# A change to a kernel

A Trainium2 kernel in raw Bass for eight cores. Each change is traced through the code before it is run; then its result is given, and at the end why.

## The inputs

The reference program's inputs, by name, type and shape, before any split over the cores:

~~~text
L0_attn_x: float32 [4, 8192, 1024]
L0_attn_w_in: float32 [128, 1024]
L0_attn_w_out: float32 [1024, 128]
L0_attn_w_gate: float32 [1024, 1024]
L0_attn_b_gate: float32 [1024]
L0_attn_log_decay: float32 [64]
L0_attn_frequency: float32 [64]
L0_attn_coupling: float32 [4, 16, 16]
L0_attn_w_mlp1: float32 [4096, 1024]
L0_attn_b_mlp1: float32 [4096]
L0_attn_w_mlp2: float32 [1024, 4096]
L0_attn_b_mlp2: float32 [1024]
L0_attn_ln1_g: float32 [1024]
L0_attn_ln1_b: float32 [1024]
L0_attn_ln2_g: float32 [1024]
L0_attn_ln2_b: float32 [1024]
L0_ffn_w_gate: int32 [3072, 1024]
L0_ffn_w_up: int32 [3072, 1024]
L0_ffn_w_down: int32 [1024, 3072]
L1_attn_ln_w: float32 [1024]
L1_attn_ln_b: float32 [1024]
L1_attn_tmk: float32 [1024]
L1_attn_tmv: float32 [1024]
L1_attn_tmr: float32 [1024]
L1_attn_decay_w: float32 [1024]
L1_attn_Wk: float32 [1024, 1024]
L1_attn_Wv: float32 [1024, 1024]
L1_attn_Wr: float32 [1024, 1024]
L1_attn_Wo: float32 [1024, 1024]
L1_ffn_U1: float32 [1024, 256]
L1_ffn_V1: float32 [256, 4096]
L1_ffn_b1: float32 [4096]
L1_ffn_U2: float32 [4096, 256]
L1_ffn_V2: float32 [256, 1024]
L1_ffn_b2: float32 [1024]
~~~

## The kernel

This version passes the check below. Parts that the changes do not touch are left out, as marked.

~~~python
import math
import contextlib
import numpy as np
import concourse.bass as bass
import concourse.mybir as mybir
from concourse.bass_utils import run_bass_kernel_spmd
F32 = mybir.dt.float32
BF16 = mybir.dt.bfloat16
I32 = mybir.dt.int32
AF = mybir.ActivationFunctionType
ALU = mybir.AluOpType
D = 1024
TT = 512
NTILE = 9
TW = TT * NTILE
EPS = 1e-5
C0 = (1.0 + EPS) ** -0.5
SC = 1.0 / 127.0
CH = 64
PI2_HI = float(np.float32(math.pi / 2))
# ... lines 21 to 27 stand in the diff
NCOL = 0
for _n, _w in COLS:
    COL[_n] = NCOL
    NCOL += _w
class Own:
    def __init__(self, e, sem):
        self.e, self.sem, self.n = e, sem, 0
    def mark(self, ins):
        ins.then_inc(self.sem, 1)
        self.n += 1
    def wait(self):
        if self.n:
            self.e.wait_ge(self.sem, self.n)
class Places:
    def __init__(self):
        self.n, self.by, self.count = {}, [], []
        self.m, self.pair, self.prev, self.full = {}, [], [], []
        had = {"act": 0, "dve": 0}
        last = {0: None, 1: None}
        def bank(key, by):
            self.n[key] = len(self.by)
            had[by] += 1
            self.by.append(by)
            self.count.append(had[by])
        def duo(key, pair):
            self.m[key] = len(self.pair)
            self.pair.append(pair)
# ... lines 55 to 62 stand in the diff
        bank(("beta2", 0), "dve")
        for g in range(GA, GB):
            if g:
                turn(g + 1)
            for b in range(4):
                if b == 2:
                    if g == 0:
                        turn(1)
                    if g + 1 < GB:
                        bank(("beta", g + 1), "dve")
                        bank(("beta2", g + 1), "dve")
                bank(("gate", g, b, 0), "act")
                bank(("gate", g, b, 1), "act")
                if g == 0 and b == 0:
                    for f in range(4):
                        bank(("fold", f), "act")
                duo(("down", g, b), b % 2)
        for g in range(GB, GC):
            for i in range(32):
                bank(("up", g, i), "act")
            turn(g + 1)
            for b in range(4):
                duo(("down", g, b), b % 2)
        for g in range(GC, GD):
            for i in range(24):
                bank(("gate", g, i), "act")
                bank(("up", g, i), "dve")
            turn(g + 1)
            for b in range(4):
                duo(("down", g, b), b % 2)
        for g in range(GD, GE):
            if g == GD:
                turn(g + 1)
            for i in range(8):
# ... lines 97 to 106 stand in the diff
                for r in range(2):
# ... lines 108 to 115 stand in the diff
            if g > GE:
                for b in range(4):
                    duo(("down", g - 1, b), (g + 1) % 2)
            duo(("q", g), g % 2)
        for b in range(4):
            duo(("down", GEND - 1, b), b % 2)
def put(nc, name, shape, dtype, at):
    return nc.alloc_sbuf_tensor_at(name, shape, dtype, offset=OFF + at)
class Net:
    def __init__(self):
        nc = self.nc = bass.Bass("TRN2", target_bir_lowering=False)
        self.stack = contextlib.ExitStack()
        self.P = Places()
        d = self.d = {}
        for nm, shape in (("xs", [TW, D]), ("cols", [128, NCOL]), ("eye", [128, 128]),
                          ("bgate", [1, D]), ("bmlp2", [1, D]), ("fb2", [1, D]), ("coup", [128, 256]),
                          ("w_in", [128, 8, 128]), ("w_in2", [128, 8, 128]), ("w_outT", [128, D]),
                          ("w_gate", [128, 8, D]), ("w1", [128, 32, 8, 128]), ("w2", [128, 32, D]),
                          ("wk", [128, 8, 8, 128]), ("wv", [128, 8, 8, 128]), ("wr", [128, 8, D]), ("wo", [128, 8, D]),
                          ("u1", [128, 2, 8, 128]), ("v1", [128, 32, 2, 128]), ("u2", [128, 2, 32, 128]),
                          ("v2", [128, 2, D])):
            d[nm] = nc.dram_tensor(nm, shape, F32, kind="ExternalInput").ap()
        for nm, shape in (("wg", [128, 24, 8, 128]), ("wu", [128, 24, 8, 128]), ("wd", [128, 24, D])):
            d[nm] = nc.dram_tensor(nm, shape, I32, kind="ExternalInput").ap()
        d["out"] = nc.dram_tensor("out", [TW - TT, D], F32, kind="ExternalOutput").ap()
        for nm in ("x1", "s1", "s2", "s3"):
            d[nm] = nc.dram_tensor(nm + "_t", [TW, D], F32, kind="Internal").ap()
        d["z2"] = nc.dram_tensor("z2_t", [TW, D], BF16, kind="Internal").ap()
        self.memory()
        self.semaphores()
    def memory(self):
        nc = self.nc
        K = 2048
        def slots(name, shape, first, dtype=BF16):
            return put(nc, name, shape, dtype, K * first)
        self.w_gate = slots("w_gate", [128, 8, D], 64)
        self.w_in = slots("w_in", [128, 8, 128], 56)
        self.w_in2 = slots("w_in2", [128, 8, 128], 57)
# ... lines 154 to 369 left out
class Sync:
# ... lines 371 to 390 left out
        before = GA + t if g < GC else GB + t if g < GD else GC + t if g < GE else GD + t
# ... lines 392 to 439 left out
    def run(self):
# ... lines 441 to 477 left out
            self.load_res(g, 0)
            self.load_res(g, 1)
            if g == GD - 1:
                for b in range(4):
                    self.load_z(GD + 1, b)
            self.load_res(g, 2)
            self.load_res(g, 3)
        for b in range(4):
            self.load_z(GD + 2, b)
        for b in range(4):
            self.load_res(GD + 1, b)
        for g in range(GD + 1, GE):
            if g + 2 < GE:
                for b in range(4):
                    self.load_z(g + 2, b)
            elif g + 2 == GE:
                for b in range(4):
                    self.load_x(GE, b)
            else:
                e.wait_ge(k.mr, 2 * (g - GD))
                e.dma_start(out=k.fb2[:, :], in_=d["fb2"][0:1, :].broadcast_to([128, D])).then_inc(k.s_fb2, 16)
            if g + 1 < GE:
                for b in range(4):
                    self.load_res(g + 1, b)
            else:
                for b in range(4):
                    self.load_x(GE + 1, b)
        for g in range(GE, GEND):
            if g > GE:
                for b in range(4):
                    self.load_res(g - 1, b)
            if g + 2 < GEND:
                for b in range(4):
                    self.load_x(g + 2, b)
        for b in range(4):
            self.load_res(GEND - 1, b)
        for b in range(4):
            k.stored(e, GEND - 1, b)
# ... lines 516 to 524 stand in the diff
            for cc in range(2):
                for b in range(4):
                    if c == 0 and cc == 0:
                        k.z_done(e, g, b)
                    o = TT * cc + 128 * b
                    f = 128 * (2 * c + cc)
                    ins = e.transpose(ps[:, o:o + 128], k.zb[b][:, f:f + 128], k.ident[:, :])
            ins.then_inc(k.pg, 1)
    def beta(self, g):
        k, e = self.k, self.e
        x = k.xnT(g)
        for nm, w in (("beta", k.w_in), ("beta2", k.w_in2)):
            key = (nm, g)
            k.free(e, key)
            if nm == "beta":
                k.emptied(e, ("t", g, 3))
            for c in range(8):
                ins = e.matmul(k.bank(key)[:, :], w[:, c, :], x[:, c, :], start=(c == 0), stop=(c == 7))
            ins.then_inc(k.pg, 1)
    def fold(self):
        k, e = self.k, self.e
        e.wait_ge(k.s_fold, 80)
        for f in range(4):
            key = ("fold", f)
            k.free(e, key)
            c, o = 128 * (f // 2), TT * (f % 2)
            e.matmul(k.bank(key)[:, :], k.cpl[:, c:c + 128], k.wot[:, o:o + TT], start=True,
                     stop=True).then_inc(k.pg, 1)
    def run_a(self):
        k, e = self.k, self.e
        e.wait_ge(k.tab, 1)
        self.turn(0)
        e.wait_ge(k.wA, 32)
        self.beta(0)
        for g in range(GA, GB):
            x = k.xnT(g)
            if g:
                self.turn(g + 1)
# ... lines 563 to 567 left out
            for b in range(4):
                if b == 2:
                    if g == 0:
                        self.turn(1)
# ... lines 572 to 597 left out
    def run_b(self):
        k, e = self.k, self.e
        for g in range(GB, GC):
# ... lines 601 to 610 left out
            self.turn(g + 1)
# ... lines 612 to 624 left out
    def run_c(self):
        k, e = self.k, self.e
        for g in range(GC, GD):
# ... lines 628 to 634 left out
                    k.free(e, key)
                    for c in range(8):
                        ins = e.matmul(k.bank(key)[:, :], k.cw[:, s, c, :], x[:, c, :], start=(c == 0), stop=(c == 7))
                    ins.then_inc(k.pg, 1)
            self.turn(g + 1)
            k.emptied(e, ("up", g, 23))
            for b in range(4):
                key = ("down", g, b)
                k.duo_free(e, key)
                ps = k.duo(key)
                for c in range(24):
                    if g == GC and b == 0 and c % 8 == 0:
                        e.wait_ge(k.s_wd[c // 8], 16)
                    for h in range(2):
                        ins = e.matmul(ps[:, TT * h:TT * h + TT], k.hc[:, c, 128 * b:128 * b + 128],
                                       k.wd[:, c, TT * h:TT * h + TT], start=(c == 0), stop=(c == 23))
                ins.then_inc(k.pd, 1)
    def run_d(self):
        k, e = self.k, self.e
        for g in range(GD, GE):
            mk, mv, mr, sb = k.mixes(g)
            if g == GD:
                self.turn(g + 1)
                e.wait_ge(k.s_wk, 16)
                e.wait_ge(k.s_wv, 16)
            e.wait_ge(k.mk, 2 * (g - GD + 1))
            for i in range(8):
                key = ("k", g, i)
                k.free(e, key)
                for c in range(8):
                    ins = e.matmul(k.bank(key)[:, :], k.wk[:, i, c, :], mk[:, c, :], start=(c == 0), stop=(c == 7))
                ins.then_inc(k.pg, 1)
                if i == 0:
                    e.wait_ge(k.mv, 2 * (g - GD + 1))
                key = ("v", g, i)
                k.free(e, key)
                for c in range(8):
                    ins = e.matmul(k.bank(key)[:, :], k.wv[:, i, c, :], mv[:, c, :], start=(c == 0), stop=(c == 7))
# ... lines 673 to 679 stand in the diff
            e.wait_ge(k.mr, 2 * (g - GD))
            for b in range(4):
                banks = [k.bank(("r", g, b, h)) for h in range(2)]
                for h in range(2):
                    k.free(e, ("r", g, b, h))
                for c in range(8):
                    for h in range(2):
                        ins = e.matmul(banks[h][:, :], mr[:, c, 128 * b:128 * b + 128],
                                       k.wr[:, c, TT * h:TT * h + TT], start=(c == 0), stop=(c == 7))
# ... lines 689 to 694 stand in the diff
                ps = k.duo(key)
                for c in range(8):
                    for h in range(2):
                        ins = e.matmul(ps[:, TT * h:TT * h + TT], sb[:, c, 128 * b:128 * b + 128],
                                       k.wo[:, c, TT * h:TT * h + TT], start=(c == 0), stop=(c == 7))
                ins.then_inc(k.pd, 1)
    def v2(self, g, b):
        k, e = self.k, self.e
        key = ("down", g, b)
        if b == 0:
            e.wait_ge(k.r2, k.P.m["q", g] + 1)
        k.duo_free(e, key)
        ps = k.duo(key)
        for c in range(2):
            for h in range(2):
                ins = e.matmul(ps[:, TT * h:TT * h + TT], k.qb[:, c, 128 * b:128 * b + 128],
                               k.v2[:, c, TT * h:TT * h + TT], start=(c == 0), stop=(c == 1))
        ins.then_inc(k.pd, 1)
    def u2(self, g, j):
        k, e = self.k, self.e
        ps = k.duo(("q", g))
        if j == 0:
            k.duo_free(e, ("q", g))
        k.emptied(e, ("v1", g, j))
        for r in range(2):
            ins = e.matmul(ps[:, TT * r:TT * r + TT], k.u2[:, r, j, :], k.eh[:, j % 8, :],
                           start=(j == 0), stop=(j == 31))
        ins.then_inc(k.pu, 1)
    def rank(self, g):
        k, e = self.k, self.e
        k.emptied(e, ("t", g, 3))
        for r in range(2):
            key = ("p", g, r)
            k.free(e, key)
            for c in range(8):
                ins = e.matmul(k.bank(key)[:, :], k.u1[:, r, c, :], k.xnT0[:, c, :], start=(c == 0), stop=(c == 7))
            ins.then_inc(k.pg, 1)
    def run_e(self):
        k, e = self.k, self.e
        e.wait_ge(k.s_u1, 16)
        self.rank(GE)
        for g in range(GE, GEND):
            k.emptied(e, ("p", g, 1))
            for j in range(32):
                if g == GE and j % 16 == 0:
                    e.wait_ge(k.s_v1[j // 16], 16)
                key = ("v1", g, j)
                k.free(e, key)
                for c in range(2):
                    ins = e.matmul(k.bank(key)[:, :], k.v1[:, j, c, :], k.pb[:, c, :], start=(c == 0), stop=(c == 1))
                ins.then_inc(k.pg, 1)
                if g == GE and j == E_LAG:
# ... lines 747 to 754 stand in the diff
                    self.v2(g - 1, E_V2.index(j))
            if g + 1 < GEND:
                self.rank(g + 1)
            for j in range(32 - E_LAG, 32):
                self.u2(g, j)
        for b in range(4):
            self.v2(GEND - 1, b)
    def run(self):
        self.run_a()
        self.run_b()
        self.run_c()
        self.run_d()
        self.run_e()
class Vector:
    def __init__(self, k, e):
        self.k, self.e, self.own = k, e, Own(e, k.own_dve)
    def st(self, g, b):
        k, e, own = self.k, self.e, self.own
        s = 4 * (g % 3) + b
        x = k.x_of(g, b)
        k.x_loaded(e, g, b)
        own.mark(e.bn_stats(k.p6[:, b, 0, :], x[:, 0:TT]))
        own.mark(e.bn_stats(k.p6[:, b, 1, :], x[:, TT:D]))
        own.wait()
        own.mark(e.bn_aggr(k.pmv[:, s, :], k.p6[:, b, :, :]))
        own.wait()
        if g < GB:
            e.tensor_add(k.pve[:, s, :], k.pmv[:, s, 1:2].broadcast_to([128, 2]), k.ep[:, :]).then_inc(k.vpre, 1)
        else:
            e.tensor_scalar(k.pve[:, s, 0:1], k.pmv[:, s, 1:2], EPS, None, ALU.add).then_inc(k.vpre, 1)
    def nm(self, g, b):
        k, e = self.k, self.e
        s = 4 * (g % 3) + b
        e.wait_ge(k.ppre, k.pre_no(g, b))
        e.tensor_scalar(k.pnm[:, s, :], k.prs[:, s, :], k.pmv[:, s, 0:1], -1.0, ALU.mult, ALU.mult).then_inc(k.nmp, 1)
    def zn(self, g, b):
        k, e = self.k, self.e
        if g < GB:
            self.nm(g, b)
        s = 4 * (g % 3) + b
        e.wait_ge(k.ppre, k.pre_no(g, b))
        if GC + 1 < g < GD:
            e.wait_ge(k.zS[b], 16 * (g - GC - 1))
        if g > 0 and b == 0:
            k.full(e, ("t", g - 1, 3))
        e.tensor_scalar(k.zb[b][:, :], k.x_of(g, b)[:, :], k.pmv[:, s, 0:1], k.prs[:, s, 0:1],
                        ALU.subtract, ALU.mult).then_inc(k.z, 1)
    def pre(self, g):
        self.st(g, 0)
        self.st(g, 1)
        self.zn(g, 0)
        self.st(g, 2)
        self.zn(g, 1)
        self.st(g, 3)
        self.zn(g, 2)
        self.zn(g, 3)
# ... lines 811 to 938 left out
    def run_a(self):
# ... lines 940 to 953 left out
        for g in range(GA, GB):
            n = g + 2
            if n <= GB:
                self.st(n, 0)
                self.st(n, 1)
                self.gp(g, 0)
                self.zn(n, 0)
                self.st(n, 2)
                self.zn(n, 1)
                self.gp(g, 1)
                self.st(n, 3)
                self.zn(n, 2)
                self.eig(g + 1)
                self.zn(n, 3)
# ... lines 968 to 999 left out
    def std(self, g, b):
        k, e, own = self.k, self.e, self.own
        r = k.res_of(g, b)
        e.wait_ge(k.fin, k.fin_no(g, b))
        own.mark(e.bn_stats(k.p6[:, b, 0, :], r[:, 0:TT]))
        own.mark(e.bn_stats(k.p6[:, b, 1, :], r[:, TT:D]))
        own.wait()
        own.mark(e.bn_aggr(k.dmv[:, b, :], k.p6[:, b, :, :]))
        own.wait()
        e.tensor_add(k.dve[:, b, :], k.dmv[:, b, 1:2].broadcast_to([128, 2]), k.ep[:, :]).then_inc(k.vd, 1)
    def nmz(self, g, b):
        k, e = self.k, self.e
        n = 4 * (g - GC) + b
        e.wait_ge(k.pdv, n + 1)
        if g > GC:
            e.wait_ge(k.zd, n - 3)
        e.tensor_scalar(k.dnm[:, b:b + 1], k.drs[:, n, 0:1], k.dmv[:, b, 0:1], -1.0, ALU.mult,
                        ALU.mult).then_inc(k.nmd, 1)
    def run_c(self):
        k = self.k
        for g in range(GC, GD):
            if g > GC:
                self.stp_c(g - 1, 3)
            for i in range(24):
                self.hc(g, i)
                if g > GC:
                    if i == 1:
                        self.post_c(g - 1, 3)
                    if i == 4:
                        self.std(g - 1, 3)
                    if i == 5:
                        self.nmz(g - 1, 3)
                if g + 1 < GD:
                    if i in (8, 11, 14, 17):
                        self.st(g + 1, (i - 8) // 3)
                    if i in (10, 13, 16, 19):
                        self.zn(g + 1, (i - 10) // 3)
# ... lines 1037 to 1040 left out
            for b in range(3):
                if g + 1 == GD and b < 2:
                    for h in range(2):
                        self.mix(GD, "kv"[b], h)
                self.stp_c(g, b)
                self.post_c(g, b)
                self.std(g, b)
                self.nmz(g, b)
# ... lines 1049 to 1065 left out
    def mix(self, g, which, h):
        k, e = self.k, self.e
        out = k.mixes(g)["kvr".index(which)]
        done, scaled = {"k": (k.mk, k.uk), "v": (k.mv, k.uv), "r": (k.mr, k.ur)}[which]
        t = g - GD if which != "r" else g - GD - 1
        e.wait_ge(scaled, 8 * t + 4 * h + 4)
        c = slice(4 * h, 4 * h + 4)
        e.tensor_add(out[:, c, :], out[:, c, :], k.xd[:, c, :]).then_inc(done, 1)
# ... lines 1074 to 1078 left out
        e.tensor_mul(k.kv[i % 2][:, :], k.kf[i % 2][:, :], k.bank(key)[:, :]).then_inc(k.rv, 1)
        cast = 8 * (g - GD - 1) + i - 1
        if cast > 0:
            e.wait_ge(k.ss, cast)
        if i == 0:
            own.wait()
        n = 8 * (g - GD) + i
        e.wait_ge(k.rv, k.P.count[k.P.n[key]])
        e.tensor_tensor_scan(k.ssq[i % 2][:, :], k.dec[:, i:i + 1].broadcast_to([128, TT]), k.kv[i % 2][:, :],
                             k.scol[:, i:i + 1], ALU.mult, ALU.add).then_inc(k.sc, 1)
        e.wait_ge(k.sc, n + 1)
        own.mark(e.tensor_copy(k.scol[:, i:i + 1], k.ssq[i % 2][:, TT - 1:TT]))
    def ro(self, g, b):
        k, e = self.k, self.e
        key = ("down", g, b)
        k.emptied(e, ("r", g, b, 1))
        k.duo_full(e, key)
        r = k.rbuf[b]
        e.tensor_mul(r[:, :], r[:, :], k.duo(key)[:, :]).then_inc(k.r2, 1)
    def y_d(self, g, b):
        k, e = self.k, self.e
        n = 4 * (g - GD) + b
        e.wait_ge(k.r2, k.P.m["down", g, b] + 1)
        k.res_loaded(e, g, b)
        r = k.rbuf[b]
        e.scalar_tensor_tensor(r[:, :], k.res[b][:, :], k.drs[:, n, 1:2], r[:, :], ALU.mult,
                               ALU.add).then_inc(k.ya, 1)
    def stp_d(self, g, b):
        self.e.wait_ge(self.k.ya, 4 * (g - GD - 1) + b + 1)
        self.stp(g, b, self.k.rbuf[b])
    def post_d(self, g, b):
        self.post(g, b, self.k.rbuf[b])
    def run_d(self):
        k, e, own = self.k, self.e, self.own
        g = GD
        self.stp_c(g - 1, 3)
        for i in range(8):
            self.state(g, i)
# ... lines 1117 to 1133 stand in the diff
            n = g + 2
            if g > GD + 1:
# ... lines 1136 to 1141 stand in the diff
                        self.y_d(g - 1, 3)
                    if i == 1:
                        self.stp_d(g - 1, 3)
                    if i == 2:
                        self.post_d(g - 1, 3)
                if i == 3:
                    self.mix(g, "r", 0)
                if i == 5:
                    self.mix(g, "r", 1)
            if n == GE:
                self.st(n, 0)
                self.st(n, 1)
            if g + 1 < GE:
                self.difference(g + 1)
                self.mix(g + 1, "k", 0)
            else:
                self.ev_turn(GE)
            if n == GE:
                self.zn(n, 0)
                self.zn(n, 1)
            self.ro(g, 0)
            self.y_d(g, 0)
            if g + 1 < GE:
                self.mix(g + 1, "k", 1)
            self.stp_d(g, 0)
            if g + 1 < GE:
                self.mix(g + 1, "v", 0)
            self.ro(g, 1)
            self.post_d(g, 0)
            self.y_d(g, 1)
            if g + 1 < GE:
                self.mix(g + 1, "v", 1)
            self.stp_d(g, 1)
            if n == GE:
                self.st(n, 2)
                self.zn(n, 2)
            self.ro(g, 2)
            self.post_d(g, 1)
            self.y_d(g, 2)
            self.stp_d(g, 2)
            if n == GE:
                self.st(n, 3)
                self.zn(n, 3)
    def y_e(self, g, b):
        k, e = self.k, self.e
        key = ("down", g, b)
        k.duo_full(e, key)
        e.tensor_add(k.ye[b][:, :], k.duo(key)[:, :], k.fb2[:, :]).then_inc(k.r2, 1)
        e.wait_ge(k.r2, k.P.m[key] + 1)
        self.stp(g, b, k.ye[b])
    def rank(self, g):
        k, e = self.k, self.e
        for r in range(2):
            key = ("p", g, r)
            k.full(e, key)
            e.tensor_copy(k.pb[:, r, :], k.bank(key)[:, :]).then_inc(k.rv, 1)
    def post_e(self, g, b):
        self.post(g, b, self.k.ye[b])
    def run_e(self):
        k, e, own = self.k, self.e, self.own
        for g in range(GE, GEND):
            n = g + 1
            if g == GE:
                self.ro(g - 1, 3)
                self.rank(g)
                self.y_d(g - 1, 3)
                self.post_d(g - 1, 2)
                self.stp_d(g - 1, 3)
                self.post_d(g - 1, 3)
                e.wait_ge(k.s_fb2, 16)
            more = n < GEND
            if more:
# ... lines 1214 to 1230 stand in the diff
            if more:
                self.ev_turn(n)
            if g > GE:
                self.y_e(g - 1, 3)
                self.post_e(g - 1, 3)
                k.duo_full(e, ("down", g - 1, 3))
            if more:
                self.rank(n)
            key = ("q", g)
            e.wait_ge(k.pu, 32 * (g - GE + 1))
            ps = k.duo(key)
            e.tensor_copy(k.qb[:, :, :].rearrange("p r f -> p (r f)"), ps[:, :]).then_inc(k.r2, 1)
        self.y_e(GEND - 1, 0)
        for b in range(1, 4):
            self.y_e(GEND - 1, b)
            self.post_e(GEND - 1, b - 1)
        self.post_e(GEND - 1, 3)
    def run(self):
        self.run_a()
        self.run_b()
        self.run_c()
        self.run_d()
        self.run_e()
class Scalar:
    def __init__(self, k, e):
        self.k, self.e, self.own = k, e, Own(e, k.own_act)
    def ev_turn(self, g):
        k, e = self.k, self.e
        x = k.xnT(g)
        gain, bias = (k.g1, k.ln1b) if g < GB else (k.gd, k.lnb)
        for c in range(4):
            key = ("t", g, c)
            k.full(e, key)
            if c == 0 and g > GD and g < GE:
                e.wait_ge(k.mk, 2 * (g - GD))
                e.wait_ge(k.mv, 2 * (g - GD))
                if g > GD + 1:
# ... lines 1268 to 1270 left out
            self.own.mark(e.activation(x[:, f, :], ps[:, 0:TT], AF.Identity, bias=bias[:, f:f + 1],
                                       scale=gain[:, f:f + 1]))
            e.activation(x[:, f + 1, :], ps[:, TT:2 * TT], AF.Identity, bias=bias[:, f + 1:f + 2],
                         scale=gain[:, f + 1:f + 2]).then_inc(k.ra, 1)
# ... lines 1275 to 1285 left out
    def fin_block(self, g, b):
        k, e = self.k, self.e
        s = 4 * (g % 2) + b
        if GC <= g < GD:
            e.wait_ge(k.r2, k.P.m["down", g, b] + 1)
        elif g < GC:
            e.wait_ge(k.pst, k.fin_no(g, b))
        else:
            e.wait_ge(k.pst, k.fin_no(g, b) - 36)
        r = k.res_of(g, b)
        e.activation(r[:, :], r[:, :], AF.Identity, bias=k.qnm[:, s:s + 1], scale=1.0).then_inc(k.fin, 1)
        self.store(g, b)
    def z_d(self, g, b):
        k, e = self.k, self.e
        n = 4 * (g - GC) + b
        e.wait_ge(k.nmd, n + 1)
        if b == 0:
            k.full(e, ("t", g + 1, 3))
        z = k.z_of(g, b)
        e.activation(z[:, :], k.res_of(g, b)[:, :], AF.Identity, bias=k.dnm[:, b:b + 1],
                     scale=k.drs[:, n, 0:1]).then_inc(k.zd, 1)
        e.wait_ge(k.zd, n + 1)
        rows = k.d["z2"][128 * n:128 * n + 128, :]
        e.dma_start(out=rows, in_=z[:, :]).then_inc(k.zS[b], 16)
    def fold(self):
        k, e = self.k, self.e
        for f in range(4):
# ... lines 1313 to 1316 left out
            e.activation(w[:, o:o + TT], k.bank(key)[:, :], AF.Copy, bias=0.0, scale=1.0).then_inc(k.ra, 1)
    def run_a(self):
# ... lines 1319 to 1322 left out
        e.activation(k.mag[:, 0:1], k.ld, AF.Sigmoid, bias=0.0, scale=1.0).then_inc(k.trig, 1)
        e.activation(k.dec, k.dw, AF.Sigmoid, bias=0.0, scale=1.0).then_inc(k.trig, 1)
        e.activation(k.sm[:, 0:1], k.fr, AF.Sin, bias=0.0, scale=0.5).then_inc(k.trig, 1)
        e.wait_ge(k.ang, 1)
        e.activation(k.sm[:, 1:2], k.sm[:, 2:3], AF.Sin, bias=0.0, scale=1.0).then_inc(k.trig, 1)
        e.wait_ge(k.drv, 5)
        self.ev_turn(0)
        for g in range(GA, GB):
            if g and g + 1 < GB:
                self.ev_turn(g + 1)
            for b in range(4):
# ... lines 1334 to 1337 left out
                for h in range(2):
                    key = ("gate", g, b, h)
                    k.full(e, key)
                    e.activation(k.gbuf[b % 2][:, TT * h:TT * h + TT], k.bank(key)[:, :], AF.Sigmoid, bias=0.0,
                                 scale=1.0).then_inc(k.ra, 1)
# ... lines 1343 to 1348 left out
                e.activation(x[:, :], x[:, :], AF.Identity, bias=k.pnm[:, s, 1:2],
                             scale=k.prs[:, s, 1:2]).then_inc(k.xl, 1)
    def run_b(self):
        k, e = self.k, self.e
        for g in range(GB, GC):
            for i in range(32):
# ... lines 1355 to 1359 left out
                e.activation(h, k.bank(key)[:, :], AF.Silu, bias=k.b1[:, i:i + 1], scale=1.0).then_inc(k.ra, 1)
                if i == 3 and g > GB:
                    self.fin_block(g - 1, 3)
            for b in range(3):
                self.fin_block(g, b)
    def run_c(self):
        k, e = self.k, self.e
        for g in range(GC, GD):
            for i in range(24):
# ... lines 1369 to 1372 left out
                e.activation(k.sg[i % 2][:, :], k.bank(key)[:, :], AF.Silu, bias=0.0, scale=SC).then_inc(k.ra, 1)
                if i == 3:
                    self.fin_block(g - 1, 3)
                if i == 6 and g > GC:
                    self.z_d(g - 1, 3)
            if g == GD - 1:
                self.ev_turn(GD)
                self.scale(GD, "k", 0, 8)
                self.scale(GD, "v", 0, 8)
            for b in range(3):
                self.fin_block(g, b)
                self.z_d(g, b)
    def scale(self, g, which, c0, c1):
        k, e = self.k, self.e
        out = k.mixes(g)["kvr".index(which)]
        nom, sem = {"k": (k.nomk, k.uk), "v": (k.nomv, k.uv), "r": (k.nomr, k.ur)}[which]
        if c0 == 0:
            e.wait_ge(k.dd, 2 * (g - GD + 1))
        for c in range(c0, c1):
            e.activation(out[:, c, :], k.dif[:, c, :], AF.Copy, bias=0.0, scale=nom[:, c:c + 1]).then_inc(sem, 1)
    def k_out(self, g, i):
        k, e = self.k, self.e
        key = ("k", g, i)
        k.full(e, key)
        if i >= 2:
            k.emptied(e, ("v", g, i - 2))
        elif g > GD:
            k.emptied(e, ("v", g - 1, i + 6))
        e.activation(k.kf[i % 2][:, :], k.bank(key)[:, :], AF.Copy, bias=0.0, scale=1.0).then_inc(k.ra, 1)
    def cast(self, g, i):
        k, e = self.k, self.e
        e.wait_ge(k.sc, 8 * (g - GD) + i + 1)
        e.activation(k.mixes(g)[3][:, i, :], k.ssq[i % 2][:, :], AF.Copy, bias=0.0, scale=1.0).then_inc(k.ss, 1)
    def sig(self, g, b):
        k, e = self.k, self.e
        if g > GD + 1:
            e.wait_ge(k.pst, k.fin_no(g - 1, b) - 36)
        for h in range(2):
            key = ("r", g, b, h)
            k.full(e, key)
            e.activation(k.rbuf[b][:, TT * h:TT * h + TT], k.bank(key)[:, :], AF.Sigmoid, bias=0.0,
                         scale=1.0).then_inc(k.ra, 1)
    def run_d(self):
        g = GD
        self.ev_turn(g + 1)
        for i in range(8):
# ... lines 1419 to 1446 stand in the diff
            self.sig(g, 1)
            if more:
# ... lines 1449 to 1455 stand in the diff
        for g in range(GE, GEND):
            for j in range(32):
                key = ("v1", g, j)
                k.full(e, key)
                m = 32 * (g - GE) + j
                if m >= 8:
                    e.wait_ge(k.pu, m - 7)
# ... lines 1463 to 1470 stand in the diff
                    self.fin_block(g - 1, (j - 14) // 6)
        self.fin_block(GEND - 2, 3)
        for b in range(4):
            self.fin_block(GEND - 1, b)
    def run(self):
        self.run_a()
        self.run_b()
        self.run_c()
        self.run_d()
        self.run_e()
class Pool:
    def __init__(self, k, e):
        self.k, self.e, self.own = k, e, Own(e, k.own_pool)
    def rs(self, g, b):
        k, e = self.k, self.e
        s = 4 * (g % 3) + b
        w = 2 if g < GB else 1
        e.wait_ge(k.vpre, k.pre_no(g, b))
        e.tensor_tensor(k.prs[:, s, 0:w], k.pve[:, s, 0:w], k.half[:, 0:w], ALU.pow).then_inc(k.ppre, 1)
    def rd(self, g, b):
        k, e = self.k, self.e
        n = 4 * (g - GC) + b
        e.wait_ge(k.vd, n + 1)
        e.tensor_tensor(k.drs[:, n, :], k.dve[:, b, :], k.half[:, :], ALU.pow).then_inc(k.pdv, 1)
    def rq(self, g, b):
        k, e = self.k, self.e
        s = 4 * (g % 2) + b
        e.wait_ge(k.vpost, k.fin_no(g, b))
        e.tensor_tensor(k.qrs[:, s:s + 1], k.qve[:, s:s + 1], k.half[:, 0:1], ALU.pow).then_inc(k.ppost, 1)
    def load(self, dst, src, sem):
        self.e.dma_start(out=dst, in_=src).then_inc(sem, 16)
    def add_a(self, g, b):
        k, e = self.k, self.e
        x = k.x_of(g, b)
        e.wait_ge(k.xl, 4 * g + b + 1)
        e.wait_ge(k.r2, k.P.m["down", g, b] + 1)
        e.tensor_add(x[:, :], x[:, :], k.gbuf[b % 2][:, :]).then_inc(k.pa, 1)
# ... lines 1508 to 1563 left out
    def run_b(self):
# ... lines 1565 to 1576 left out
        for g in range(GB, GC):
# ... lines 1578 to 1586 left out
            self.rq(g, 0)
            self.add_b(g, 2)
            self.rq(g, 1)
            self.add_b(g, 3)
            self.rq(g, 2)
            self.rq(g, 3)
    def run_c(self):
# ... lines 1594 to 1597 left out
        for g in range(GC, GD):
            if g > GC:
                self.rq(g - 1, 3)
# ... lines 1601 to 1608 left out
                self.load(k.wk[:, :, :, :], d["wk"][:, :, :, :], k.s_wk)
                k.full(e, ("up", g, 7))
                self.load(k.wv[:, :, :, :], d["wv"][:, :, :, :], k.s_wv)
                k.full(e, ("up", g, 11))
                self.load(k.wr[:, :, :], d["wr"][:, :, :], k.s_wr)
                k.full(e, ("up", g, 15))
                self.load(k.wo[:, :, :], d["wo"][:, :, :], k.s_wo)
            for b in range(3):
                self.rq(g, b)
                self.rd(g, b)
    def run_d(self):
        k, e, d = self.k, self.e, self.k.d
        self.rq(GD - 1, 3)
        self.rd(GD - 1, 3)
        for g in range(GD + 1, GE):
            if g > GD + 1:
                self.rq(g - 1, 3)
            if g + 2 == GE:
                self.rs(GE, 0)
                self.rs(GE, 1)
            if g + 1 == GE:
                k.full(e, ("k", g, 1))
                self.load(k.u1[:, :, :, :], d["u1"][:, :, :, :], k.s_u1)
                k.full(e, ("k", g, 5))
                self.load(k.v1[:, 0:16, :, :], d["v1"][:, 0:16, :, :], k.s_v1[0])
                k.full(e, ("k", g, 7))
                self.load(k.v1[:, 16:32, :, :], d["v1"][:, 16:32, :, :], k.s_v1[1])
                k.full(e, ("v", g, 7))
                self.load(k.u2[:, :, :, :], d["u2"][:, :, :, :], k.s_u2)
                self.load(k.v2[:, :, :], d["v2"][:, :, :], k.s_v2)
            self.rq(g, 0)
            self.rq(g, 1)
            if g + 2 == GE:
                self.rs(GE, 2)
            self.rq(g, 2)
            if g + 2 == GE:
                self.rs(GE, 3)
    def run_e(self):
# ... lines 1647 to 1658 stand in the diff
        self.run_a()
        self.run_b()
        self.run_c()
        self.run_d()
        self.run_e()
def build_fused():
    k = Net()
    blk = k.stack.enter_context(k.nc.Block())
    @blk.tensor
    def _(e):
        Tensor(k, e).run()
    @blk.vector
    def _(e):
        Vector(k, e).run()
    @blk.scalar
    def _(e):
        Scalar(k, e).run()
    @blk.gpsimd
    def _(e):
        Pool(k, e).run()
    @blk.sync
    def _(e):
        Sync(k, e).run()
    k.stack.close()
    return k.nc
def stage_s(W):
    W = np.asarray(W)
    o, i = W.shape[0] // 128, W.shape[1] // 128
    return np.ascontiguousarray(W.reshape(o, 128, i, 128).transpose(3, 0, 2, 1))
def stage_t(W):
    W = np.asarray(W)
    i = W.shape[1] // 128
    return np.ascontiguousarray(W.reshape(W.shape[0], i, 128).transpose(2, 1, 0))
def stage_cols(v):
    return np.ascontiguousarray(np.asarray(v).reshape(-1, 128).T)
_NCS = {}
def _get_nc(name, fn):
    if name not in _NCS:
# ... lines 1697 to 1755 left out
~~~

## The check

Each version is built for the chip and then run in the instruction-level simulator with its race detector on. The run must end, and the outputs must be finite and agree with the reference within bounds. A version can fail by a data race, a semaphore race, a deadlock, NaN or inf, wrong values, a read of memory that it has not written, or a refusal by the build. The simulator fills memory that was never written with NaN and refuses most reads of bytes that still belong to an earlier tile. The race detector takes semaphore waits and drains, with what follows from them, as order. Queue order serves between TensorE's matmuls and transposes, except in the row-tile case below; on another engine it does not order a compute instruction's write after an earlier compute instruction's read, whatever the distance. It also counts as data races, when nothing orders them, two engines on one PSUM bank and 32-partition quadrant, reads included; two matmuls from different row tiles of one tiling mode into one bank and quadrant; and two Pool instructions in which different Q7 cores both read or both write the same 16 partitions, the cores being counted from each operand's start partition. A wait on an engine's compute instruction covers its earlier compute instructions. Most reads of SBUF or PSUM bytes last written under another tensor's name are refused, padding included.

## Change 1, to the kernel above

~~~diff
--- before.py
+++ after.py
@@ -21,7 +21,7 @@
 PI2_LO = math.pi / 2 - PI2_HI
 OFF = 16512
 GA, GB, GC, GD, GE, GEND = 0, 9, 18, 27, 36, 44
-E_TURN, E_LAG, E_V2 = 24, 4, (6, 12, 18, 27)
+E_TURN, E_LAG, E_V2 = (23, 26), 4, (6, 12, 18, 28)
 COLS = (("b1", 32), ("ln1g", 8), ("ln1b", 8), ("ln2g", 8), ("ln2b", 8), ("lnw", 8), ("lnb", 8), ("tmk", 8),
         ("tmv", 8), ("tmr", 8), ("dw", 8), ("fb1", 32), ("flag", 1), ("ld", 1), ("fr", 1))
 COL = {}
@@ -55,8 +55,8 @@
             self.prev.append(last[pair])
             self.full.append(sum(key[0] == "down" for key in self.m))
             last[pair] = self.m[key]
-        def turn(g):
-            for c in range(4):
+        def turn(g, part=0, of=1):
+            for c in range(4 // of * part, 4 // of * (part + 1)):
                 bank(("t", g, c), "act" if g < GB or GD <= g < GE else "dve")
         turn(0)
         bank(("beta", 0), "dve")
@@ -97,10 +97,11 @@
                 bank(("k", g, i), "act")
                 bank(("v", g, i), "dve")
             if g > GD:
-                turn(g + 1)
                 for b in range(4):
                     bank(("r", g, b, 0), "act")
                     bank(("r", g, b, 1), "act")
+                    if b == 0:
+                        turn(g + 1)
                     duo(("down", g, b), b % 2)
         for g in range(GE, GEND):
             if g == GE:
@@ -108,8 +109,8 @@
                     bank(("p", g, r), "dve")
             for j in range(32):
                 bank(("v1", g, j), "act")
-                if j == E_TURN and g + 1 < GEND:
-                    turn(g + 1)
+                if j in E_TURN and g + 1 < GEND:
+                    turn(g + 1, E_TURN.index(j), 2)
             if g + 1 < GEND:
                 for r in range(2):
                     bank(("p", g + 1, r), "dve")
@@ -516,9 +517,9 @@
 class Tensor:
     def __init__(self, k, e):
         self.k, self.e = k, e
-    def turn(self, g):
-        k, e = self.k, self.e
-        for c in range(4):
+    def turn(self, g, part=0, of=1):
+        k, e = self.k, self.e
+        for c in range(4 // of * part, 4 // of * (part + 1)):
             key = ("t", g, c)
             k.free(e, key)
             ps = k.bank(key)[:, :].bitcast(BF16)
@@ -673,7 +674,6 @@
                 ins.then_inc(k.pg, 1)
             if g == GD:
                 continue
-            self.turn(g + 1)
             if g == GD + 1:
                 e.wait_ge(k.s_wr, 16)
                 e.wait_ge(k.s_wo, 16)
@@ -689,6 +689,7 @@
                         if c == 7:
                             ins.then_inc(k.pg, 1)
                 if b == 0:
+                    self.turn(g + 1)
                     e.wait_ge(k.ss, 8 * (g - GD))
                 key = ("down", g, b)
                 k.duo_free(e, key)
@@ -747,8 +748,8 @@
                     e.wait_ge(k.s_u2, 16)
                 if j >= E_LAG:
                     self.u2(g, j - E_LAG)
-                if j == E_TURN and g + 1 < GEND:
-                    self.turn(g + 1)
+                if j in E_TURN and g + 1 < GEND:
+                    self.turn(g + 1, E_TURN.index(j), 2)
                 if g > GE and j in E_V2:
                     if g == GE + 1 and j == E_V2[0]:
                         e.wait_ge(k.s_v2, 16)
@@ -1117,17 +1118,15 @@
             if i == 0:
                 self.post_c(g - 1, 3)
             if i == 1:
-                self.std(g - 1, 3)
-            if i == 2:
-                self.nmz(g - 1, 3)
                 self.difference(g + 1)
+            if i == 3:
+                self.mix(g + 1, "k", 0)
             if i == 4:
-                self.mix(g + 1, "k", 0)
+                self.mix(g + 1, "k", 1)
             if i == 5:
-                self.mix(g + 1, "k", 1)
+                self.mix(g + 1, "v", 0)
             if i == 6:
-                self.mix(g + 1, "v", 0)
-        self.mix(g + 1, "v", 1)
+                self.mix(g + 1, "v", 1)
         own.wait()
         own.mark(e.tensor_mul(k.scol[:, :], k.scol[:, :], k.flag[:, 0:1].broadcast_to([128, 8])))
         for g in range(GD + 1, GE):
@@ -1136,6 +1135,11 @@
                 self.ro(g - 1, 3)
             for i in range(8):
                 self.state(g, i)
+                if g == GD + 1:
+                    if i == 0:
+                        self.std(GD - 1, 3)
+                    if i == 1:
+                        self.nmz(GD - 1, 3)
                 if g > GD + 1:
                     if i == 0:
                         self.post_d(g - 1, 2)
@@ -1214,17 +1218,19 @@
                 self.st(n, 0)
                 self.st(n, 1)
                 self.zn(n, 0)
-                self.st(n, 2)
-                self.zn(n, 1)
-                self.st(n, 3)
             if g > GE:
                 self.y_e(g - 1, 0)
             if more:
+                self.st(n, 2)
+                self.zn(n, 1)
+            if g > GE:
+                self.post_e(g - 1, 0)
+                self.y_e(g - 1, 1)
+            if more:
+                self.st(n, 3)
                 self.zn(n, 2)
                 self.zn(n, 3)
             if g > GE:
-                self.post_e(g - 1, 0)
-                self.y_e(g - 1, 1)
                 self.post_e(g - 1, 1)
                 self.y_e(g - 1, 2)
                 self.post_e(g - 1, 2)
@@ -1419,28 +1425,31 @@
             self.k_out(g, i)
             if i == 0:
                 self.fin_block(g - 1, 3)
-            if i in (3, 4):
-                self.scale(g + 1, "k", 4 * i - 12, 4 * i - 8)
-            if i in (5, 6):
-                self.scale(g + 1, "v", 4 * i - 20, 4 * i - 16)
-        self.z_d(g - 1, 3)
+            if i in (2, 3):
+                self.scale(g + 1, "k", 4 * i - 8, 4 * i - 4)
+            if i in (4, 5):
+                self.scale(g + 1, "v", 4 * i - 16, 4 * i - 12)
         for g in range(GD + 1, GE):
             more = g + 1 < GE
             for i in range(8):
                 self.k_out(g, i)
                 if i:
                     self.cast(g, i - 1)
-                if i < 4:
-                    self.scale(g, "r", 2 * i, 2 * i + 2)
+                if i < 5:
+                    self.scale(g, "r", (0, 1, 3, 4, 6)[i], (1, 3, 4, 6, 8)[i])
+                if g == GD + 1 and i == 4:
+                    self.z_d(GD - 1, 3)
                 if g > GD + 1:
-                    if i == 1:
+                    if i == 0:
+                        self.fin_block(g - 1, 1)
+                    if i == 2:
                         self.fin_block(g - 1, 2)
-                    if i == 4:
+                    if i == 5:
                         self.fin_block(g - 1, 3)
             self.cast(g, 7)
+            self.sig(g, 0)
             if more:
                 self.ev_turn(g + 1)
-            self.sig(g, 0)
             if more:
                 self.scale(g + 1, "k", 0, 8)
                 self.scale(g + 1, "v", 0, 4)
@@ -1449,7 +1458,6 @@
                 self.scale(g + 1, "v", 4, 8)
             self.fin_block(g, 0)
             self.sig(g, 2)
-            self.fin_block(g, 1)
             self.sig(g, 3)
     def run_e(self):
         k, e = self.k, self.e
@@ -1463,8 +1471,8 @@
                 e.activation(k.eh[:, j % 8, :], k.bank(key)[:, :], AF.Gelu_apprx_tanh, bias=k.fb1[:, j:j + 1],
                              scale=1.0).then_inc(k.ra, 1)
                 if j == 3 and g == GE:
-                    self.fin_block(g - 1, 2)
-                    self.fin_block(g - 1, 3)
+                    for b in (1, 2, 3):
+                        self.fin_block(g - 1, b)
                 if j == 3 and g > GE + 1:
                     self.fin_block(g - 2, 3)
                 if g > GE and j in (14, 20, 26):
@@ -1647,12 +1655,11 @@
         for g in range(GE, GEND):
             if g == GE:
                 self.rq(g - 1, 3)
-            if g + 1 < GEND:
-                for b in range(4):
+            for b in range(5):
+                if b < 4 and g + 1 < GEND:
                     self.rs(g + 1, b)
-            if g > GE:
-                for b in range(4):
-                    self.rq(g - 1, b)
+                if b > 0 and g > GE:
+                    self.rq(g - 1, b - 1)
         for b in range(4):
             self.rq(GEND - 1, b)
     def run(self):
~~~

### Trace

1. Hunks, in order.
 - Constants: `E_TURN` becomes `(23, 26)`, and the last `E_V2` entry goes from 27 to 28.
 - `Places.turn` takes `part` and `of`; phase D lists r(0,·) before t; phase E lists t in halves.
 - `Tensor.turn`, `run_d` and `run_e` follow the same moves.
 - Vector D: `std`/`nmz(GD-1,3)` move to step GD+1; `difference` and the mixes shift.
 - Vector E: `st`, `zn`, `y_e`, `post_e` interleave.
 - Scalar D: `scale` indices, `z_d(GD-1,3)`, `fin_block(·,1)`, and `sig` before `ev_turn`.
 - Scalar E: three `fin_block` calls at j=3.
 - Pool E: `rs` and `rq` interleave.

2. Turn ranges. With of=1, `range(4 // of * part, 4 // of * (part + 1))` gives 0..3. With of=2 the parts give 0,1 and 2,3. `z_done` sits under `c == 0 and cc == 0`, so part 0 waits for all four zb blocks and part 1 inherits that. `E_TURN.index(j)` is 0 at j=23 and 1 at j=26, in both Places and Tensor.

3. Phase D banks. New sequence: k7, v7, r00, r01, t0, t1, t2, t3, r10. TensorE issues r(0,0), r(0,1), `self.turn(g + 1)`, down 0, r(1,·): the same order. Scalar's "act" evictions must follow it: `self.sig(g, 0)`, then `ev_turn(g + 1)`, then the scales and `sig(g, 1)`. They do. For g+1=GE the t entries are "dve"; Vector evicts v0..v7, then runs `ev_turn(GE)`. The counts match.

4. Does that order lock? Taking four single banks as the rotation (the function is left out), t0 waits for k7, t1 for v7, t2 for r00, t3 for r01. `sig(g,0)` empties the r banks before `ev_turn`. It waits only for `fin_no(g - 1, 0)`, posted in the previous Vector step. r(0) itself now precedes the turn and needs `mr` at 2*(g-GD), from `mix(g,"r",1)` at Vector i=5, which needs Scalar's scale through i=4. Nothing there needs the turn. Down 0 waits for `ss`, whose last cast precedes `sig(g,0)`. No cycle.

5. The r pieces. (0,1),(1,3),(3,4),(4,6),(6,8) cover 0..8. `ur` has risen 4 by i=2 and 8 by i=4; `mix` r halves at Vector i=3 and i=5 need 4 and 8. `state(i)` needs cast(i-2), issued at Scalar i-1. It closes. Is mr still being read when scale overwrites it? Scalar already waited `full` on r(g-1,3,1) in `sig`.

6. Step GD. Scalar issues k halves at i=2,3 (0..4, 4..8) and v halves at i=4,5. Vector mixes them at i=3,4,5,6, needing uk 12, uk 16, uv 12, uv 16: each produced one i earlier. Scalar's first scale waits `dd` ≥ 4, from `difference(GD+1)` after state(1); Scalar's `k_out(2)` needs only state(0). No lock. Does removing `std` and `nmz` expose a write after read in `difference`? The GD mixes are earlier on Vector. `state` waits on `rv` for its own multiply, issued after those mixes, and a wait covers the engine's earlier instructions. Dif's readers were covered by the mixes' `uk`/`uv` waits.

7. The moved chain: `fin_block(GD-1,3)` at Scalar GD i=0; `std` after state(GD+1,0); Pool `rd` on vd 36; `nmz` after state(GD+1,1) on pdv 36; `z_d` at Scalar GD+1 i=4 on nmd 36. Scalar's k_out 0..4 and casts 0..3 need Vector only through state(3), and states 0..3 need nothing after `z_d`. Order in vd, pdv, nmd and zd is kept. Rows 35 of z2 feed step GE-1, much later.

8. Could `z_of(GD-1,3)` or the res tile be reused before the later `z_d`? Their layout and `load_res` waits are left out. Scalar's scale r, cast and sig show no zS wait, so aliasing them would need some unprinted order even before. `z_d` reads the tile after `std`, so a load ordered after zd covers both. Nothing printed breaks.

9. `fin_block(g-1,1)` at i=0 of the next step: `post_d(g-1,1)` follows `ro(g-1,2)`, which needs `sig(g-1,2)`, already issued. The fin order stays 0,1,2,3. Its qnm slot, parity based, is rewritten in step g+1, whose Vector work follows Scalar's later r evictions. For GE-1, block 1 goes to j=3 of GE with 2 and 3, so none is lost. Sync's `load_res(g+1,1)` may come later, but `y_d(g+1,1)` runs after the i loop.

10. Phase E banks: t0, t1, v24, v25, v26, t2, t3, v27. With four banks v26 waits for t0, t2 for t1, v29 for t2. Vector runs `ev_turn(n)` after `y_e(g-1,2)`, which needs v2 at j=18, and before `y_e(g-1,3)`, which needs j=28. So t0 and t1 drain without j=26. Scalar at j=26 waits for `post_e(g-1,2)`, before `ev_turn`. Free of cycles.

11. Vector E against Pool. Pool: rs0, rs1, rq0, rs2, rq1, rs3, rq2, rq3. Vector: st0, st1, zn0, y_e0, st2, zn1, post0, y_e1, st3, zn2, zn3, post1, y_e2. rq0 needs y_e0; zn1 needs rs1; zn2 needs rs2, behind rq0; zn3 needs rs3, behind rq1 and y_e1, which precedes st3. Every wait has an earlier source. At g=GE only rs runs after `rq(g - 1, 3)`; at the last g only rq. vpre, ppre, z and vpost keep their block order. Pool operands all start at partition 0.

12. Statistics buffers: `st` ends its bn_aggr with `own.wait()`, so p6 reuse is ordered. zb overwritten by `zn(n,0)` waits for full t(n-1,3), still the last chunk. `y_e` on ye[b] follows the previous post through many later own waits.

13. Forecast: no fault found. The riskiest move is the late `z_d(GD-1,3)`, closed for progress by nmd 36 from `nmz` after state(1); its memory aliasing is unprinted and leaves the residual doubt. The version should pass.

Verdict before the run: it passes the check (chance of passing: 80 in 100).

### Result

The version passed the check. It also gave the right result on a Trainium2 chip.

## Why change 1 passed

A near version deadlocked:

~~~text
DeadlockException: Deadlock detected!
simulate(): machine quiescent with 5 timeline(s) still parked — deadlock:
  Core 0: DVE waits for PL, PL waits for DVE.
  Core 0: DVE is stuck at I-22971 (EventSemaphore, just before kernel.py:841): rs_post (Sem210) is 104 and must be >= 105. PL I-28414 (TensorTensor, kernel.py:1507) would add 1, but comes 3 instructions after I-28411, where PL is stuck; 31 more instructions would add to it.
[cut]
~~~

From that version to this one:

~~~diff
--- before.py
+++ after.py
@@ -1656,10 +1656,9 @@
             if g == GE:
                 self.rq(g - 1, 3)
-            if g + 1 < GEND:
-                for b in range(4):
+            for b in range(5):
+                if b < 4 and g + 1 < GEND:
                     self.rs(g + 1, b)
-            if g > GE:
-                for b in range(4):
-                    self.rq(g - 1, b)
+                if b > 0 and g > GE:
+                    self.rq(g - 1, b - 1)
         for b in range(4):
             self.rq(GEND - 1, b)
~~~

The near version broke at the Pool order in phase E. Vector now issues `self.post_e(g - 1, 0)` before `self.st(n, 3)`. Pool's `rs(n, 3)` waits on `vpre` from that `st`, and `post_e` needs Pool's `rq(g - 1, 0)`; its own wait is in left-out lines.

In the pass g = GE + 1 the near version ran all four `rs` before any `rq`. Vector held at the post, so `st(n, 3)` never issued; Pool held at `rs(n, 3)`, so `rq(g - 1, 0)` never issued. The message fits: `rs_post` is 104 and needs 105. With the `rq` of nine B steps, nine C steps and eight D steps, 36 + 36 + 32 = 104, so the missing 105th increment is `rq(GE, 0)`, in the pass g = GE + 1. Its TensorTensor three instructions past the stuck point fits the wait and pow of `rs(n, 3)` and the wait of `rq`; the 31 others fit 32 − 1.

Here `self.rq(g - 1, b - 1)` inside `for b in range(5)` puts `rq` 0 right after `rs` 1, both fed by Vector work already issued. `rs` 3 follows `rq` 1, whose `y_e(g - 1, 1)` precedes `st(n, 3)`. The deciding rule, that an in-order queue cannot pass its own wait, is in the code's order and the message.

The trace in hindsight. The forecast was right. Step 11 decided it: its Pool order rs0, rs1, rq0, rs2, rq1, rs3, rq2, rq3 and its Vector order recount correctly, and every wait has an earlier source. Step 13 nevertheless ranked `z_d(GD-1,3)` as riskiest.

Step 4 is false in "It waits only for `fin_no(g - 1, 0)`": `sig` also calls `k.full` on two r banks. Step 6 is false in "needs only state(0)": `k_out` also calls `k.full` on its k bank. Neither changes the finding, since TensorE fills those banks earlier.

Steps 4 and 10 assumed four single banks; step 8 left aliasing open, and steps 9 and 12 lean on unprinted post code. The pass settles step 8's doubt for the simulator's run, and the chip run gave the right result.

To carry over. When a change interleaves one engine's steps that wait on another engine's two kinds of result, list both queues in order and check that each wait's source is issued ahead of anything that waits back; here the `rs`/`rq` order on Pool had to follow Vector's new `st`/`post_e` order.
